# A change to a kernel

A Trainium2 kernel in raw Bass for eight cores. Each change is traced through the code before it is run; then its result is given, and at the end why.

## The inputs

From the reference program:

~~~python
kernel_name = 'mk_seq_postln_d1_jaxref_2048_8fdde7'
def setup_inputs(seed: int = 0):
    np.random.seed(seed)
    _w = jnp.asarray
    def _L0_attn_setup():
        import jax, jax.numpy as jnp
        import numpy as np
        import math
        H = 16
        DN = 128
        DR = 64
        DV = 128
        ROPE_BASE = 10000.0
        def _rope_cos_sin(seq_len, dim, dtype):
            inv_freq = 1.0 / ROPE_BASE ** (jnp.arange(0, dim, 2, dtype=jnp.float32) / dim)
            t = jnp.arange(seq_len, dtype=jnp.float32)
            freqs = t[:, None] * inv_freq[None, :]
            return (jnp.cos(freqs).astype(dtype), jnp.sin(freqs).astype(dtype))
        def _apply_rope(x, cos, sin):
            half = x.shape[-1] // 2
            x1, x2 = (x[..., :half], x[..., half:])
            c = cos[None, :, None, :]
            s = sin[None, :, None, :]
            return jnp.concatenate([x1 * c - x2 * s, x1 * s + x2 * c], axis=-1)
        key = jax.random.key(seed)
        ks = jax.random.split(key, 5)
        hidden = 2048
        B, S = (1, 2048)
        q_size = H * (DN + DR)
        v_size = H * DV
        std = 0.02
        return {'hidden_states': jax.random.normal(ks[0], (B, S, hidden), jnp.float32), 'Wq': jax.random.normal(ks[1], (q_size, hidden), jnp.float32) * std, 'Wk': jax.random.normal(ks[2], (q_size, hidden), jnp.float32) * std, 'Wv': jax.random.normal(ks[3], (v_size, hidden), jnp.float32) * std, 'Wo': jax.random.normal(ks[4], (hidden, v_size), jnp.float32) * std}
    _L0_attn_in = _L0_attn_setup()
    def _L0_ffn_setup():
        import jax, jax.numpy as jnp
        import numpy as np
        EPS = 1e-08
        def _quantize(w):
            gamma = jnp.mean(jnp.abs(w))
            return jnp.clip(jnp.round(w / (gamma + EPS)), -1.0, 1.0)
        def _bitlinear(x, w):
            return jnp.matmul(x, _quantize(w).T)
        key = jax.random.key(seed)
        k1, k2, k3, k4 = jax.random.split(key, 4)
        d, h = (2048, 5632)
        x = jax.random.normal(k1, (4, 2048, d), dtype=jnp.float32)
        w1 = jax.random.normal(k2, (h, d), dtype=jnp.float32)
        w2 = jax.random.normal(k3, (h, d), dtype=jnp.float32)
        w3 = jax.random.normal(k4, (d, h), dtype=jnp.float32)
        return {'x': x, 'w1': w1, 'w2': w2, 'w3': w3}
    _L0_ffn_in = _L0_ffn_setup()
    _d = {
        "L0_attn_hidden_states": _L0_attn_in["hidden_states"],
        "L0_attn_Wq": _L0_attn_in["Wq"],
        "L0_attn_Wk": _L0_attn_in["Wk"],
        "L0_attn_Wv": _L0_attn_in["Wv"],
        "L0_attn_Wo": _L0_attn_in["Wo"],
        "L0_ffn_w1": _L0_ffn_in["w1"],
        "L0_ffn_w2": _L0_ffn_in["w2"],
        "L0_ffn_w3": _L0_ffn_in["w3"],
    }
    _x0 = _d["L0_attn_hidden_states"]
    _d["L0_attn_hidden_states"] = jax.random.normal(jax.random.fold_in(jax.random.key(seed), 1), (2, 8192, 2048), dtype=_x0.dtype)
    del _x0
    return _d
~~~

## The kernel

This version passes the check below. Parts that the changes do not touch are left out, as marked.

~~~python
import math
from contextlib import ExitStack
import numpy as np
import concourse.bass as bass
import concourse.mybir as mybir
from concourse.bass_utils import run_bass_kernel_spmd
F32 = mybir.dt.float32
BF16 = mybir.dt.bfloat16
AF = mybir.ActivationFunctionType
ALU = mybir.AluOpType
AX = mybir.AxisListType
NCORE = 8
B, S, D = 2, 8192, 2048
H, DN, DR = 16, 128, 64
QK = H * (DN + DR)
FH = 5632
TOK = 2048
SC_NOPE = 1.0 / math.sqrt(128.0)
EPS_LN = 1e-5
GAMMA_EPS = 1e-8
W_NELEM = float(FH * D)
BASE = 16512
OUT_TOK = True
def rope_perm():
    perm = list(range(2048))
    for g in range(4):
        for i in range(4):
            perm += [2048 + (4 * g + i) * 64 + r for r in range(32)]
    for g in range(4):
        for i in range(4):
            perm += [2048 + (4 * g + i) * 64 + 32 + r for r in range(32)]
    return np.asarray(perm)
def rope_tables():
    inv_freq = (np.float32(1.0) / (np.float32(10000.0) ** (
        np.arange(0, DR, 2, dtype=np.float32) / np.float32(DR)))).astype(np.float32)
    t = np.arange(S, dtype=np.float32)
    freqs = t[:, None] * inv_freq[None, :]
    cos = np.cos(freqs).astype(np.float32)
    sin = np.sin(freqs).astype(np.float32)
    c2 = np.ascontiguousarray(np.tile(cos.T, (4, 1)))
    s2 = np.ascontiguousarray(np.tile(sin.T, (4, 1)))
    return c2, s2
class Mem:
    def __init__(self, nc):
        self.nc = nc
        self.top = BASE
        self.small()
        self.stage0 = self.top
        self.proj()
        self.top = self.stage0
        self.attn()
        self.top = self.stage0
        self.oproj()
        self.ffn()
    def put(self, name, cols, dtype, rows=128):
        size = cols * (4 if dtype == F32 else 2)
        off = (self.top + 31) // 32 * 32
        assert off + size <= 229344, (name, off, size)
        self.top = off + size
        return self.nc.alloc_sbuf_tensor_at(name, [rows, cols], dtype, offset=off)[:, :]
    def at(self, name, off, cols, dtype, rows=128):
        return self.nc.alloc_sbuf_tensor_at(name, [rows, cols], dtype, offset=off)[:, :]
# ... lines 63 to 115 left out
        assert self.top <= self.attn_off, self.top
        self.attn_o = self.at("attn_o", self.attn_off, 32768, BF16)
    def oproj(self):
        self.wo = self.put("wo", 32768, BF16)
        self.y = [self.put(f"y{i}", 2048, F32) for i in range(2)]
        self.x1s = [self.put(f"x1s{i}", 2048, BF16) for i in range(2)]
        assert self.top <= self.stage0 + 32 + 90112
    def ffn(self):
        self.x1t = self.at("x1t", self.attn_off, 32768, BF16)
        self.yb = [self.at(f"yb{i}", self.attn_off + 8192 * i, 2048, F32) for i in range(8)]
        self.top = self.stage0
        self.h = self.put("h_sb", 45056, BF16)
        self.top = (self.top + 63) // 32 * 32
        w0 = self.top
        self.wf = [self.put(f"wf{i}", 2048, F32) for i in range(3)]
        w1 = self.top
        self.sgA = self.put("sgA", 2048, BF16)
        self.sgB = self.put("sgB", 2048, BF16)
        self.wq = [self.put(f"wq{i}", 2048, BF16) for i in range(4)]
        w2 = self.top
        self.sig = [self.put(f"sig{i}", 512, F32) for i in range(2)]
        self.xr = [self.at(f"xr{i}", w1 + 22528 + 1024 * i, 512, BF16) for i in range(2)]
        assert self.top <= self.attn_off, self.top
        self.w3 = [self.at("w3_0", w0, 11264, BF16), self.at("w3_1", w1, 11264, BF16)]
        assert w0 + 22528 <= w1 and w1 + 24576 <= w2
        self.yst = [self.at(f"yst{i}", w2 + 2048 * i, 512, F32) for i in range(2)]
SEMS = (
    ["init"]
    + [f"x_in{i}" for i in range(4)] + [f"w_in{i}" for i in range(24)] + ["tab_in0", "tab_in1"]
    + [f"start{i}" for i in range(4)]
    + ["pe_chain", "act_evac", "dve_evac", "dve_rope", "sq_rope", "norm_mm", "norm_max", "norm_row", "norm_red"]
    + [f"k_out{i}" for i in range(6)] + [f"v_out{i}" for i in range(8)]
    + ["gt_in0", "gt_in1", "gamma_red", "gamma_acc", "gamma_pe", "gamma_act", "gamma_dve", "mh_dve", "mh_act"]
    + ["mh_pe", "mh_bc", "kq_in0", "kq_in1", "v_in0", "v_in1", "s_ready", "s_read", "l_acc", "l_join", "av_mm",
       "l_col", "l_inv", "l_row", "l_bc", "o_evac"]
    + ["eye_in", "wo_in", "xo_in0", "xo_in1", "o_mm", "y3", "y3_bn", "y3_mv", "y3_ln", "y3_rs", "x1_norm", "x1_out0", "x1_out1", "xt_mm",
       "xt_ev"]
    + ["wf_in0", "wf_in1", "wf_in2", "sgn_act", "quant", "w3_sign", "w3_quant", "w3_out", "up_mm", "sig_act", "h_out", "w3_in0", "w3_in1", "xr_in0",
       "xr_in1", "dn_mm", "y4", "y4_out0", "y4_out1"] + [f"yb_in{i}" for i in range(8)]
    + ["y5", "y5_bn", "y5_mv", "y5_ln", "y5_rs", "y5_norm"] + [f"fin{i}" for i in range(8)]
)
GAMMA = [(i, name, r) for i, name in enumerate(("w1t", "w2t", "w3t")) for r in range(44)]
NG = len(GAMMA)
UNITS = [(1, quad, c) for quad in range(5) for c in range(4)] \
    + [(0, quad, c) for quad in range(5) for c in range(4)] \
    + [(0, quad, c) for c in range(4, 12) for quad in range(5)] \
    + [(0, quad, c) for quad in range(5) for c in range(12, 16)]
NNORM = len(UNITS)
VCHUNKS = list(range(12, 16)) + list(range(12))
GAMMA_UNIT0 = 6
def unit_tiles(quad):
    return (16, 20, 17, 21, 18, 22, 19, 23) if quad == 4 else tuple(range(4 * quad, 4 * quad + 4))
class ProjCount:
    def __init__(self):
        self.first, self.unit, self.evac = [], [], []
        self.act_after, self.pairs_after = [], []
        self.x_end, self.w_end = {}, {}
        act = pairs = 0
        for u, (q, quad, c) in enumerate(UNITS):
            self.first.append(len(self.unit))
            for j, tl in enumerate(unit_tiles(quad)):
                self.unit.append(u)
                if quad == 4:
                    pairs += j % 2
                    self.evac.append(("dve_evac", pairs if j % 2 else pairs + 1))
                else:
                    act += 1
                    self.evac.append(("act_evac", act))
                self.x_end[c] = self.w_end[(0 if q else 24) + tl] = len(self.unit)
            self.act_after.append(act)
            self.pairs_after.append(pairs)
        self.n_qk, self.act_qk = len(self.unit), act
        for i, c in enumerate(VCHUNKS):
            for _ in range(16):
                act += 1
                self.evac.append(("act_evac", act))
            self.x_end[c if c >= 12 else 16 + c] = self.n_qk + 16 * (i + 1)
        self.n = len(self.evac)
        self.act = act
P = ProjCount()
ROPE_UNITS = [u for u, (_, quad, _) in enumerate(UNITS) if quad == 4]
GAMMA_OF = {u: i for i, u in enumerate([u for u, (_, quad, _) in enumerate(UNITS) if quad < 4 and u >= GAMMA_UNIT0])}
GAMMA_V0 = len(GAMMA_OF)
def pe_proj(pe, m, s, pp):
    def norm(u):
        _, quad, _ = UNITS[u]
        b = 3072 + 512 * (u % 2)
        if quad == 4:
            pe.wait_ge(s["sq_rope"], P.pairs_after[u])
        else:
            pe.wait_ge(s["act_evac"], P.act_after[u])
        if u >= 2:
            pe.wait_ge(s["norm_max"], u - 1)
        for j in range(4):
            ps = pp[32 * j:32 * j + 32, b:b + 512]
            if quad == 4:
                ch = P.first[u] + 2 * j
                pe.matmul(ps, m.ones_bf, m.sqs[ch % 8], start=True, stop=False)
                mm = pe.matmul(ps, m.ones_bf, m.sqs[(ch + 1) % 8], start=False, stop=True)
            else:
                mm = pe.matmul(ps, m.ones_bf, m.sqs[(P.first[u] + j) % 8], start=True, stop=True)
        mm.then_inc(s["norm_mm"], 1)
    for f in range(16):
        if f % 4 == 0:
            pe.wait_ge(s[f"start{f // 4}"], 80)
        for tl in range(4):
            mm = pe.matmul(pp[:, 512 * tl:512 * tl + 512], m.w[:, tl * 2048 + f * 128:tl * 2048 + f * 128 + 128],
                           m.x[0][:, f * 512:(f + 1) * 512], start=(f == 0), stop=(f == 15))
            if f == 15:
                mm.then_inc(s["pe_chain"], 1)
    for u, (q, quad, c) in enumerate(UNITS):
        if u == 0:
            continue
        x = m.x[c % 4]
        if quad == 0 and (q or c >= 4):
            pe.wait_ge(s[f"x_in{c % 4}"], 16 * (c // 4 + (1 if c % 4 else 0)))
        for j, tl in enumerate(unit_tiles(quad)):
            ch = P.first[u] + j
            if c == 0:
                pe.wait_ge(s[f"w_in{tl}"], (16 if q else 32) - (16 if tl < 4 else 0))
            if ch >= 6:
                name, value = P.evac[ch - 6]
# ... lines 238 to 242 left out
            mm.then_inc(s["pe_chain"], 1)
            if j == 1 and u:
                norm(u - 1)
    for i, c in enumerate(VCHUNKS):
        x = m.x[c % 4]
        if c < 12:
            pe.wait_ge(s[f"x_in{c % 4}"], 16 * (c // 4 + (5 if c % 4 else 4)))
        for dvc in range(4):
            if i == 0:
                pe.wait_ge(s[f"w_in{4 * dvc}"], 48 if dvc else 32)
            for tb in range(4):
                ch = P.n_qk + 16 * i + 4 * dvc + tb
# ... lines 255 to 261 left out
                mm.then_inc(s["pe_chain"], 1)
            if i == 0 and dvc == 0:
                norm(NNORM - 1)
            if i == 15 and dvc == 0:
                pe.wait_ge(s["gamma_acc"], 3)
                pe.wait_ge(s["norm_max"], NNORM)
                pe.matmul(pp[0:1, 3072:3076], m.ones_f[:, 0:1], m.gacc, start=True, stop=True).then_inc(s["gamma_pe"], 1)
            if i == 15 and dvc == 1:
                pe.wait_ge(s["gamma_dve"], 1)
                pe.matmul(pp[:, 3584:3587], m.ones_row, m.grow[0:1, 0:3], start=True, stop=True).then_inc(
# ... lines 272 to 274 left out
NQB = 64
SUM_AT = 6
KQ_DMAS = 10
def tile_slot(QB, t):
    return QB * 32 + t + (QB - (1 if t < SUM_AT else 0) if QB else 0)
def sum_slot(QB):
    return tile_slot(QB + 1, SUM_AT) - 1 if QB + 1 < NQB else tile_slot(QB, 31) + 1
def pe_attn(pe, m, s, pp):
    pe.wait_ge(s["act_evac"], P.act)
# ... lines 284 to 299 left out
    def row_sum(QB):
        sl = sum_slot(QB)
        b = 1024 * (sl % 3)
        pe.wait_ge(s["s_read"], sl - 2)
        pe.wait_ge(s["l_join"], QB + 1)
        for j in range(4):
            for half in range(2):
                q = 512 * half + 128 * j
                mm = pe.matmul(pp[32 * j:32 * j + 32, b:b + 128], m.ones_f, m.lacc[QB % 2][:, q:q + 128],
                               start=(half == 0), stop=(half == 1))
        mm.then_inc(s["s_ready"], 1)
    for QB in range(NQB):
# ... lines 312 to 316 left out
        for t in range(0, 32, 2):
            if QB and t == SUM_AT:
                row_sum(QB - 1)
            for x in range(2):
# ... lines 321 to 346 left out
def pe_oproj(pe, m, s, pp):
    for tb in range(16):
        pe.wait_ge(s["o_evac"], 61 + tb // 4)
        for j in range(4):
            c = tb * 4 + j
            if tb == 0:
                pe.wait_ge(s["s_read"], sum_slot(NQB - 1) + 1)
                pe.wait_ge(s["wo_in"], 256)
            else:
                pe.wait_ge(s["y3"], c - 3)
            for h in range(16):
                mm = pe.matmul(pp[:, 512 * j:512 * j + 512], m.attn_o[:, h * 2048 + tb * 128:h * 2048 + tb * 128 + 128],
                               m.wo[:, h * 2048 + j * 512:h * 2048 + j * 512 + 512], start=(h == 0), stop=(h == 15))
            mm.then_inc(s["o_mm"], 1)
            if j == 2 and tb:
                pe_turn(pe, m, s, pp, tb - 1)
def pe_turn(pe, m, s, pp, tb):
    pe.wait_ge(s["x1_norm"], tb + 1)
    if tb == 0:
        pe.wait_ge(s["eye_in"], 16)
        pe.wait_ge(s["o_evac"], 64)
    for j in range(4):
        if tb:
            pe.wait_ge(s["xt_ev"], 4 * tb + j - 3)
        for i in range(4):
            k = 4 * j + i
            mm = pe.matmul(pp[:, 2048 + 512 * j + 128 * i:2048 + 512 * j + 128 * i + 128],
                           m.x1s[tb % 2][:, k * 128:(k + 1) * 128], m.eye, start=True, stop=True)
        mm.then_inc(s["xt_mm"], 1)
def pe_ffn(pe, m, s, pp):
    for fh in range(2):
        for o in range(22):
            go = fh * 22 + o
            for tc in range(4):
                u = 4 * go + tc
                b = 1024 * (u % 4)
                if u >= 4:
                    pe.wait_ge(s["h_out"], u - 3)
                else:
                    pe.wait_ge(s["xt_ev"], (16, 32, 62, 64)[tc])
                    pe.wait_ge(s["y3"], 64)
                if fh == 1 and o == 0:
                    pe.wait_ge(s["y4"], 64)
                for x in range(2):
                    if tc == 0:
                        pe.wait_ge(s["quant"], 2 * go + x + 1)
                    wq = m.wq[(2 * go + x) % 4]
                    for f in range(16):
                        mm = pe.matmul(pp[:, b + 512 * x:b + 512 * x + 512], wq[:, f * 128:(f + 1) * 128],
                                       m.x1t[:, f * 2048 + tc * 512:f * 2048 + tc * 512 + 512],
                                       start=(f == 0), stop=(f == 15))
                mm.then_inc(s["up_mm"], 1)
                if u == 0:
                    pe_turn(pe, m, s, pp, 15)
        pe.wait_ge(s["h_out"], 88 * (fh + 1))
        if fh == 0:
            for j in range(4):
                pe.wait_ge(s[f"w3_in{j % 2}"], 16 * (j // 2 + 1))
                for tb in range(16):
                    c = j * 16 + tb
                    if c >= 8:
                        pe.wait_ge(s["y4"], c - 7)
                    pe_down(pe, m, s, pp, c, tb, m.w3[j % 2])
        else:
            for hf in range(2):
                for j in range(4):
                    p = hf * 4 + j
                    pe.wait_ge(s[f"w3_in{p % 2}"], 16 * (p // 2 + 3))
                    for i in range(8):
                        c = p * 8 + i
                        if c >= 8:
                            pe.wait_ge(s["y5"], c - 7)
                        pe_down(pe, m, s, pp, c, hf * 8 + i, m.w3[p % 2])
def pe_down(pe, m, s, pp, c, tb, w3):
    b = 512 * (c % 8)
    for f in range(22):
        mm = pe.matmul(pp[:, b:b + 512], m.h[:, f * 2048 + tb * 128:f * 2048 + tb * 128 + 128],
                       w3[:, f * 512:(f + 1) * 512], start=(f == 0), stop=(f == 21))
    mm.then_inc(s["dn_mm"], 1)
def act_proj(act, m, s, pp):
    for u, (q, quad, c) in enumerate(UNITS):
        if quad == 4:
            continue
        for j in range(4):
            ch = P.first[u] + j
            ps = pp[:, 512 * (ch % 6):512 * (ch % 6) + 512]
            act.wait_ge(s["pe_chain"], ch + 1)
            if ch >= 6:
                act.wait_ge(s[f"k_out{ch % 6}"], 16 * (ch // 6))
                if P.evac[ch - 6][0] == "dve_evac":
                    act.wait_ge(s["sq_rope"], P.evac[ch - 6][1])
            if q:
                act.mul(out=m.kst[ch % 6], in_=ps, mul=SC_NOPE)
            else:
                act.copy(out=m.kst[ch % 6], in_=ps)
            if ch >= 8:
                act.wait_ge(s["norm_mm"], P.unit[ch - 8] + 1)
            act.activation(out=m.sqs[ch % 8], in_=ps, func=AF.Square, scale=SC_NOPE if q else 1.0).then_inc(
                s["act_evac"], 1)
    for i in range(16):
        v = m.vst[i % 2].rearrange("p (h k d) -> p h k d", h=16, k=4)
        for dvc in range(4):
            if i >= 2:
                act.wait_ge(s[f"v_out{4 * (i % 2) + dvc}"], 16 * (i // 2))
            for tb in range(4):
                ch = P.n_qk + 16 * i + 4 * dvc + tb
                act.wait_ge(s["pe_chain"], ch + 1)
                act.copy(out=v[:, 4 * dvc:4 * dvc + 4, tb, :],
                         in_=pp[:, 512 * (ch % 6):512 * (ch % 6) + 512].rearrange("p (h d) -> p h d", h=4)).then_inc(
                    s["act_evac"], 1)
            if i == 15 and dvc == 0:
                act.wait_ge(s["gamma_pe"], 1)
                act.copy(out=m.grow, in_=pp[0:1, 3072:3076]).then_inc(s["gamma_act"], 1)
            if i == 15 and dvc == 1:
                act.wait_ge(s["gamma_pe"], 2)
                act.copy(out=m.thr, in_=pp[:, 3584:3587]).then_inc(s["gamma_act"], 1)
# ... lines 463 to 470 left out
def act_attn(act, m, s, pp):
    act.wait_ge(s["mh_bc"], 1)
    def row_sum(QB):
        sl = sum_slot(QB)
        act.wait_ge(s["s_ready"], sl + 1)
        if QB:
            act.wait_ge(s["l_col"], 16 * QB)
        act.copy(out=m.lrow, in_=pp[:, 1024 * (sl % 3):1024 * (sl % 3) + 128]).then_inc(s["s_read"], 1)
    for QB in range(NQB):
        h = QB // 4
        for t in range(32):
            if QB and t == SUM_AT:
                row_sum(QB - 1)
            g = QB * 32 + t
# ... lines 485 to 494 left out
    def turn(tb):
        for j in range(4):
            act.wait_ge(s["xt_mm"], 4 * tb + j + 1)
            act.copy(out=m.x1t.rearrange("p (k n) -> p k n", k=16)[:, 4 * j:4 * j + 4, tb * 128:(tb + 1) * 128],
                     in_=pp[:, 2048 + 512 * j:2560 + 512 * j].rearrange("p (k n) -> p k n", k=4)).then_inc(
                s["xt_ev"], 1)
    for tb in range(16):
# ... lines 502 to 510 left out
def act_rstd(act, m, s, y, tb):
    act.wait_ge(s[y + "_mv"], tb + 1)
    if tb >= 2:
        act.wait_ge(s["x1_norm" if y == "y3" else "y5_norm"], tb - 1)
    elif y == "y5":
        act.wait_ge(s["x1_norm"], 16)
    act.activation(out=m.lnv[tb % 2], in_=m.mv[tb % 2][:, 1:2], func=AF.Ln, bias=m.eps).then_inc(s[y + "_ln"], 1)
    act.wait_ge(s[y + "_ln"], tb + 1)
    act.activation(out=m.rstd[tb % 2], in_=m.lnv[tb % 2], func=AF.Exp, scale=-0.5).then_inc(s[y + "_rs"], 1)
def act_sign(act, m, s, n):
    x, o = n % 2, n // 2
    act.wait_ge(s[f"wf_in{x}"], 16 * (o + 1))
    if n:
        act.wait_ge(s["quant"], n)
    if x == 0 and o:
        act.wait_ge(s["w3_out"], 16 * o)
    act.sign(out=m.sgA, in_=m.wf[x], bias=m.negthr[:, x:x + 1])
    act.sign(out=m.sgB, in_=m.wf[x], bias=m.thr[:, x:x + 1]).then_inc(s["sgn_act"], 1)
def act_sign3(act, m, s, o):
    act.wait_ge(s["wf_in2"], 16 * (o + 1))
    act.wait_ge(s["quant"], 2 * (o + 1))
    act.sign(out=m.sgA, in_=m.wf[2], bias=m.negthr[:, 2:3])
    act.sign(out=m.sgB, in_=m.wf[2], bias=m.thr[:, 2:3]).then_inc(s["w3_sign"], 1)
def act_ffn(act, m, s, pp):
    for fh in range(2):
        for o in range(22):
            go = fh * 22 + o
            for tc in range(4):
                u = 4 * go + tc
                act.wait_ge(s["up_mm"], u + 1)
                if u >= 2:
                    act.wait_ge(s["h_out"], u - 1)
                if fh == 1 and o == 0 and tc < 2:
                    act.wait_ge(s[f"y4_out{tc}"], 16 * 32)
                act.activation(out=m.sig[u % 2], in_=pp[:, 1024 * (u % 4):1024 * (u % 4) + 512], func=AF.Sigmoid,
                               scale=0.5).then_inc(s["sig_act"], 1)
                if tc < 2 and o < 21:
                    act_sign(act, m, s, 2 * (go + 1) + tc)
                if tc == 2 and o < 21:
                    act_sign3(act, m, s, go + 1)
        if fh == 0:
            act.wait_ge(s["dn_mm"], 64)
            act_sign(act, m, s, 44)
            act_sign(act, m, s, 45)
            act_sign3(act, m, s, 22)
    for tb in range(16):
        act_rstd(act, m, s, "y5", tb)
def dve_proj(dve, m, s, pp):
    def norm_max(u):
        q, quad, c = UNITS[u]
        col = quad * 4 + c if q else 20 + quad * 16 + c
        dve.wait_ge(s["norm_mm"], u + 1)
        dve.tensor_reduce(out=m.nmx[:, col:col + 1], in_=pp[:, 3072 + 512 * (u % 2):3584 + 512 * (u % 2)], axis=AX.X,
                          op=ALU.max).then_inc(s["norm_max"], 1)
    def gamma(gi):
        dve.wait_ge(s[f"gt_in{gi % 2}"], 16 * (gi // 2 + 1))
        dve.tensor_reduce(out=m.gpart[:, gi:gi + 1], in_=m.gt[gi % 2], axis=AX.X, op=ALU.add,
                          apply_absolute_value=True).then_inc(s["gamma_red"], 1)
    def rope(u, n_unit):
        for i in range(4):
# ... lines 571 to 598 left out
            dve.tensor_tensor(out=q2, in0=k2, in1=k2, op=ALU.mult).then_inc(s["sq_rope"], 1)
    for u, (q, quad, c) in enumerate(UNITS):
        if quad == 4:
            rope(u, ROPE_UNITS.index(u))
        if u:
            norm_max(u - 1)
        if u in GAMMA_OF:
            gamma(GAMMA_OF[u])
    norm_max(NNORM - 1)
    for n in range(NG - GAMMA_V0):
# ... lines 609 to 622 left out
    dve.tensor_scalar(out=m.negthr, in0=m.thr, scalar1=-1.0, scalar2=None, op0=ALU.mult).then_inc(s["gamma_dve"], 1)
def dve_bound(dve, m, s):
    v = m.nvals.rearrange("a (j n) -> a j n", j=4)
    dve.wait_ge(s["norm_row"], 64)
    dve.tensor_reduce(out=m.qred.rearrange("a (j q) -> a j q", j=4),
                      in_=v[:, :, 0:20].rearrange("a j (q c) -> a j q c", c=4), axis=AX.X, op=ALU.max)
    dve.tensor_reduce(out=m.kred.rearrange("a (j q) -> a j q", j=4),
                      in_=v[:, :, 20:100].rearrange("a j (q c) -> a j q c", c=16), axis=AX.X, op=ALU.max).then_inc(
        s["norm_red"], 1)
    dve.wait_ge(s["norm_red"], 1)
    for g in range(4):
        for red, at in ((m.kred, 40), (m.qred, 56)):
            mh = dve.tensor_scalar(out=m.nrow[0:1, at + 4 * g:at + 4 * g + 4],
                                   in0=red.rearrange("a (j q) -> a q j", j=4)[:, g, :],
                                   scalar1=red[0:1, 5 * g + 4:5 * g + 5], scalar2=None, op0=ALU.add)
    mh.then_inc(s["mh_dve"], 1)
    dve.wait_ge(s["mh_dve"], 1)
    dve.tensor_tensor(out=m.nrow[0:1, 72:88], in0=m.nrow[0:1, 40:56], in1=m.nrow[0:1, 56:72],
                      op=ALU.mult).then_inc(s["mh_dve"], 1)
INV_AT = 14
EVAC_AT = 22
def dve_attn(dve, m, s, pp):
    def invert(QB):
        dve.wait_ge(s["l_col"], 16 * (QB + 1))
        if QB >= 2:
            dve.wait_ge(s["l_row"], 16 * (QB - 1))
        dve.reciprocal(out=m.rcol[QB % 2], in_=m.lcol[QB % 2]).then_inc(s["l_inv"], 1)
    def join(QB):
        dve.wait_ge(s["l_acc"], 32 * (QB + 1))
        dve.tensor_tensor(out=m.lacc[QB % 2], in0=m.lacc[QB % 2], in1=m.lodd[QB % 2], op=ALU.add).then_inc(
            s["l_join"], 1)
    def evacuate(QB):
        h, q0 = QB // 4, (QB % 4) * 512
        b = 3072 + 512 * (QB % 2)
        dve.wait_ge(s["l_bc"], 16 * (QB + 1))
        dve.wait_ge(s["av_mm"], 32 * (QB + 1))
        dve.tensor_tensor(out=m.attn_o[:, h * 2048 + q0:h * 2048 + q0 + 512], in0=pp[:, b:b + 512], in1=m.rl,
                          op=ALU.mult).then_inc(s["o_evac"], 1)
    for QB in range(NQB):
        for t in range(32):
            g = QB * 32 + t
            if QB and t == 1:
                join(QB - 1)
            if QB and t == INV_AT:
                invert(QB - 1)
            if QB and t == EVAC_AT:
                evacuate(QB - 1)
            dve.wait_ge(s["s_read"], tile_slot(QB, t) + 1)
            acc = (m.lacc, m.lodd)[t % 2][QB % 2]
            if t < 2:
                if QB >= 2:
                    dve.wait_ge(s["s_ready"], sum_slot(QB - 2) + 1)
                dve.tensor_copy(out=acc, in_=m.pt[g % 4]).then_inc(s["l_acc"], 1)
            else:
                dve.wait_ge(s["l_acc"], g - 1)
                dve.tensor_tensor(out=acc, in0=acc, in1=m.pt[g % 4], op=ALU.add).then_inc(s["l_acc"], 1)
    join(NQB - 1)
    invert(NQB - 1)
    evacuate(NQB - 1)
def dve_oproj(dve, m, s, pp):
    for tb in range(16):
        y, mv, rs = m.y[tb % 2], m.mv[tb % 2], m.rstd[tb % 2]
        for j in range(4):
            c = tb * 4 + j
            sl = slice(j * 512, (j + 1) * 512)
            dve.wait_ge(s["o_mm"], c + 1)
            dve.wait_ge(s[f"xo_in{tb % 2}"], 16 * (tb // 2 + 1))
            dve.tensor_tensor(out=y[:, sl], in0=pp[:, sl], in1=y[:, sl], op=ALU.add).then_inc(s["y3"], 1)
            dve.wait_ge(s["y3"], c + 1)
            if tb >= 2:
                dve.wait_ge(s["y3_mv"], tb - 1)
            dve.bn_stats(out=m.bst[tb % 2][:, 6 * j:6 * j + 6], in_=y[:, sl]).then_inc(s["y3_bn"], 1)
        dve.wait_ge(s["y3_bn"], 4 * tb + 4)
        if tb >= 2:
            dve.wait_ge(s["x1_norm"], tb - 1)
        dve.bn_aggr(out=mv, in_=m.bst[tb % 2]).then_inc(s["y3_mv"], 1)
        dve.wait_ge(s["y3_rs"], tb + 1)
        if tb >= 2:
            dve.wait_ge(s["xt_mm"], 4 * (tb - 1))
            dve.wait_ge(s[f"x1_out{tb % 2}"], 16 * (tb // 2))
        dve.tensor_scalar(out=m.x1s[tb % 2], in0=y, scalar1=mv[:, 0:1], scalar2=rs, op0=ALU.subtract,
                          op1=ALU.mult).then_inc(s["x1_norm"], 1)
        if tb == 12:
            dve_quant(dve, m, s, 0)
        if tb == 13:
            dve_quant(dve, m, s, 1)
            dve_quant3(dve, m, s, 0)
def dve_quant(dve, m, s, n):
    dve.wait_ge(s["sgn_act"], n + 1)
    if n >= 4:
        dve.wait_ge(s["up_mm"], 4 * (n // 2 - 1))
    dve.tensor_tensor(out=m.wq[n % 4], in0=m.sgA, in1=m.sgB, op=ALU.add).then_inc(s["quant"], 1)
def dve_quant3(dve, m, s, o):
    dve.wait_ge(s["w3_sign"], o + 1)
    dve.tensor_tensor(out=m.sgA, in0=m.sgA, in1=m.sgB, op=ALU.add).then_inc(s["w3_quant"], 1)
def dve_ffn(dve, m, s, pp):
    for fh in range(2):
        for o in range(22):
            go = fh * 22 + o
            for tc in range(4):
                u = 4 * go + tc
                b = 1024 * (u % 4) + 512
                dve.wait_ge(s["sig_act"], u + 1)
                if fh == 1 and o == 0:
                    dve.wait_ge(s["dn_mm"], 64)
                dve.tensor_tensor(out=m.h[:, o * 2048 + tc * 512:o * 2048 + tc * 512 + 512], in0=pp[:, b:b + 512],
                                  in1=m.sig[u % 2], op=ALU.mult).then_inc(s["h_out"], 1)
                if tc < 2 and o < 21:
                    dve_quant(dve, m, s, 2 * (go + 1) + tc)
                if tc == 2 and o < 21:
                    dve_quant3(dve, m, s, go + 1)
        if fh == 0:
            for j in range(4):
                for tb in range(16):
                    c = j * 16 + tb
                    dve.wait_ge(s["dn_mm"], c + 1)
                    dve.wait_ge(s[f"xr_in{c % 2}"], 16 * (c // 2 + 1))
                    if c >= 2:
                        dve.wait_ge(s[f"y4_out{c % 2}"], 16 * (c // 2))
                    dve.scalar_tensor_tensor(out=m.yst[c % 2], in0=pp[:, 512 * (c % 8):512 * (c % 8) + 512], scalar=0.25,
                                             in1=m.xr[c % 2], op0=ALU.mult, op1=ALU.add).then_inc(s["y4"], 1)
            dve_quant(dve, m, s, 44)
            dve_quant(dve, m, s, 45)
            dve_quant3(dve, m, s, 22)
    for hf in range(2):
        for j in range(4):
            for i in range(8):
                c = (hf * 4 + j) * 8 + i
                tb = hf * 8 + i
                y = m.yb[i]
                sl = slice(j * 512, (j + 1) * 512)
                dve.wait_ge(s["dn_mm"], 64 + c + 1)
                dve.wait_ge(s[f"yb_in{i}"], 16 * (hf + 1))
                dve.scalar_tensor_tensor(out=y[:, sl], in0=pp[:, 512 * (c % 8):512 * (c % 8) + 512], scalar=0.25,
                                         in1=y[:, sl], op0=ALU.mult, op1=ALU.add).then_inc(s["y5"], 1)
                dve.wait_ge(s["y5"], c + 1)
                if hf:
                    dve.wait_ge(s["y5_mv"], i + 1)
                else:
                    dve.wait_ge(s["y3_mv"], 16)
                dve.bn_stats(out=m.bst[i][:, 6 * j:6 * j + 6], in_=y[:, sl]).then_inc(s["y5_bn"], 1)
                if j == 3:
                    mv, rs = m.mv[tb % 2], m.rstd[tb % 2]
                    dve.wait_ge(s["y5_bn"], c + 1)
                    if tb >= 2:
                        dve.wait_ge(s["y5_norm"], tb - 1)
                    dve.bn_aggr(out=mv, in_=m.bst[i]).then_inc(s["y5_mv"], 1)
                    dve.wait_ge(s["y5_rs"], tb + 1)
                    dve.tensor_scalar(out=y, in0=y, scalar1=mv[:, 0:1], scalar2=rs, op0=ALU.subtract,
                                      op1=ALU.mult).then_inc(s["y5_norm"], 1)
def pool_init(pool, m, s):
    for t, v in ((m.ones_bf, 1.0), (m.ones_f, 1.0), (m.ones_row, 1.0), (m.eps, EPS_LN), (m.gacc, 0.0), (m.nrow, 0.0)):
        pool.memset(t, v).then_inc(s["init"], 1)
def pool_proj(pool, m, s, d):
    def x(n):
        c = n % 16
        if n >= 4:
            pool.wait_ge(s["pe_chain"], P.x_end[n - 4])
        pool.dma_start(out=m.x[c % 4], in_=d["xc"][c * 128:(c + 1) * 128, :]).then_inc(s[f"x_in{c % 4}"], 16)
    def w(n):
        tl = n % 24
        if n >= 24:
            pool.wait_ge(s["pe_chain"], P.w_end[n - 24])
        pool.dma_start(out=m.w[:, tl * 2048:(tl + 1) * 2048],
                       in_=d["wqt" if n < 24 else "wkt"][tl * 128:(tl + 1) * 128, :]).then_inc(s[f"w_in{tl}"], 16)
    for f in range(4):
        for tl in range(4):
            pool.dma_start(out=m.w[:, tl * 2048 + f * 512:tl * 2048 + f * 512 + 512],
                           in_=d["wqt"][tl * 128:(tl + 1) * 128, f * 512:(f + 1) * 512]).then_inc(s[f"start{f}"], 16)
        pool.dma_start(out=m.x[0][:, f * 2048:(f + 1) * 2048], in_=d["xc"][0:128, f * 2048:(f + 1) * 2048]).then_inc(
            s[f"start{f}"], 16)
    for n in range(1, 4):
        x(n)
    for n in list(range(4, 24)) + list(range(24, 40)) + [24 + tl for tl in unit_tiles(4)]:
        w(n)
    for n in range(4, 16):
        x(n)
    for dvc in range(4):
        pool.wait_ge(s["pe_chain"], P.w_end[24 + 4 * dvc + 3])
        pool.dma_start(out=m.wv[:, dvc * 8192:(dvc + 1) * 8192], in_=d["wvt"][dvc * 128:(dvc + 1) * 128, :]).then_inc(
            s[f"w_in{4 * dvc}"], 16)
    for n in range(16, 28):
        x(n)
def pool_attn(pool, m, s, d):
    def rows(h):
        pool.dma_start(out=m.wo[:, h * 2048:(h + 1) * 2048], in_=d["wot"][h * 128:(h + 1) * 128, :]).then_inc(
            s["wo_in"], 16)
    pool.dma_start(out=m.eye, in_=d["eye"]).then_inc(s["eye_in"], 16)
    for i in range(4):
        pool.wait_ge(s["av_mm"], 32 * (4 * i + 2) + 8)
        rows(12 + i)
    for i in range(12):
        pool.wait_ge(s["av_mm"], 32 * (60 + i // 3) + (3, 12, 20)[i % 3])
        rows(i)
def wait_proj_stores(e, s):
    for i in range(6):
        e.wait_ge(s[f"k_out{i}"], 16 * (P.n_qk // 6))
    for i in range(8):
        e.wait_ge(s[f"v_out{i}"], 16 * 8)
def sp_proj(sp, m, s, d):
    def gamma(gi):
        _, name, r = GAMMA[gi]
        if gi >= 2:
            sp.wait_ge(s["gamma_red"], gi - 1)
        sp.dma_start(out=m.gt[gi % 2], in_=d[name][r * 128:(r + 1) * 128, :]).then_inc(s[f"gt_in{gi % 2}"], 16)
    def tables(n):
        q, _, c = UNITS[ROPE_UNITS[n]]
        for i, name in enumerate(("cscq", "cssq") if q else ("csc", "css")):
            sp.dma_start(out=m.tab[n % 2][:, 512 * i:512 * i + 512], in_=d[name][:, c * 512:(c + 1) * 512]).then_inc(
                s[f"tab_in{n % 2}"], 16)
    tables(0)
    tables(1)
    for u, (q, quad, c) in enumerate(UNITS):
        dst = d["qscr" if q else "kscr"]
        if u in GAMMA_OF:
            gamma(GAMMA_OF[u])
        for j, tl in enumerate(unit_tiles(quad)):
            ch = P.first[u] + j
            name, value = P.evac[ch]
            sp.wait_ge(s[name], value)
            sp.dma_start(out=dst[tl * 128:(tl + 1) * 128, c * 512:(c + 1) * 512], in_=m.kst[ch % 6]).then_inc(
                s[f"k_out{ch % 6}"], 16)
        if quad == 4 and ROPE_UNITS.index(u) + 2 < len(ROPE_UNITS):
            tables(ROPE_UNITS.index(u) + 2)
    for i, c in enumerate(VCHUNKS):
        v = m.vst[i % 2].rearrange("p (h n) -> p h n", h=16)
        for dvc in range(4):
            n = 4 * i + dvc
            if GAMMA_V0 + n < NG:
                gamma(GAMMA_V0 + n)
            sp.wait_ge(s["act_evac"], P.act_qk + 4 * (n + 1))
            sp.dma_start(out=d["vscr"][dvc * 512:(dvc + 1) * 512, c * 512:(c + 1) * 512].rearrange(
                "(h p) n -> p h n", p=128), in_=v[:, 4 * dvc:4 * dvc + 4, :]).then_inc(s[f"v_out{4 * (i % 2) + dvc}"], 16)
            if n == 1:
                sp.wait_ge(s["norm_max"], NNORM)
                for j in range(4):
                    sp.dma_start(out=m.nvals[0:1, NNORM * j:NNORM * (j + 1)], in_=m.nmx[32 * j:32 * j + 1, :]).then_inc(
                        s["norm_row"], 16)
            if i == 15 and dvc == 0:
                sp.wait_ge(s["v_out0"], 16 * 8)
                sp.wait_ge(s["v_out4"], 16 * 8)
                sp_values(sp, m, s, d, 0)
        if i == 13:
            for k in range(6):
                sp.wait_ge(s[f"k_out{k}"], 16 * (P.n_qk // 6))
            sp_keys(sp, m, s, d, 0)
def sp_keys(sp, m, s, d, h):
    p = h % 2
    cb = 2048 + (h // 4) * 128 + (h % 4) * 32
    kq = s[f"kq_in{p}"]
    sp.dma_start(out=m.qn[p], in_=d["qscr"][h * 128:(h + 1) * 128, :]).then_inc(kq, 16)
    for r in (0, 64):
        sp.dma_start(out=m.qr[p][r:r + 32, :], in_=d["qscr"][cb:cb + 32, :]).then_inc(kq, 16)
        sp.dma_start(out=m.qr[p][r + 32:r + 64, :], in_=d["qscr"][cb + 512:cb + 544, :]).then_inc(kq, 16)
    sp.dma_start(out=m.kn[p], in_=d["kscr"][h * 128:(h + 1) * 128, :]).then_inc(kq, 16)
    for r, k0 in ((0, 0), (64, 4096)):
        sp.dma_start(out=m.kr[p][r:r + 32, :], in_=d["kscr"][cb:cb + 32, k0:k0 + 4096]).then_inc(kq, 16)
        sp.dma_start(out=m.kr[p][r + 32:r + 64, :], in_=d["kscr"][cb + 512:cb + 544, k0:k0 + 4096]).then_inc(kq, 16)
def sp_values(sp, m, s, d, h):
    sp.dma_start(out=m.vh[h % 2], in_=d["vscr"][h * 128:(h + 1) * 128, :]).then_inc(s[f"v_in{h % 2}"], 16)
def sp_attn(sp, m, s, d):
    def head(h):
        if h >= 2:
            sp.wait_ge(s["s_ready"], tile_slot(4 * (h - 2) + 3, 31) + 1)
        sp_keys(sp, m, s, d, h)
        if h >= 2:
            sp.wait_ge(s["av_mm"], 128 * (h - 1))
        sp_values(sp, m, s, d, h)
# ... lines 891 to 895 left out
    for QB in range(NQB):
        sp.wait_ge(s["s_read"], sum_slot(QB) + 1)
        sp.dma_start(out=m.lcol[QB % 2], in_=m.lrow[0:128:32, :]).then_inc(s["l_col"], 16)
        sp.wait_ge(s["l_inv"], QB + 1)
        row = d["rscr"][QB % 2:QB % 2 + 1, :]
        sp.dma_start(out=row.rearrange("a (p n) -> (a p) n", n=4), in_=m.rcol[QB % 2]).then_inc(s["l_row"], 16)
        sp.wait_ge(s["l_row"], 16 * (QB + 1))
        if QB:
            sp.wait_ge(s["o_evac"], QB)
        sp.dma_start(out=m.rl, in_=row.broadcast_to([128, 512])).then_inc(s["l_bc"], 16)
        if QB % 4 == 3 and QB // 4 + 2 < 16:
            head(QB // 4 + 2)
def sp_oproj(sp, m, s, d):
    def load(tb):
        sp.dma_start(out=m.y[tb % 2], in_=d["xo"][tb * 128:(tb + 1) * 128, :]).then_inc(s[f"xo_in{tb % 2}"], 16)
    sp.wait_ge(s["av_mm"], 32 * NQB)
    load(0)
    load(1)
    sp_wf(sp, m, s, d, 0)
    for tb in range(16):
        sp.wait_ge(s["x1_norm"], tb + 1)
        sp.dma_start(out=d["x1scr"][tb * 128:(tb + 1) * 128, :], in_=m.x1s[tb % 2]).then_inc(s[f"x1_out{tb % 2}"], 16)
        if tb < 14:
            load(tb + 2)
        if tb == 14:
            sp_wf(sp, m, s, d, 1)
            sp_w3q(sp, m, s, d, 0)
def sp_wf(sp, m, s, d, o):
    for x, name in enumerate(("w1t", "w2t", "w3t")):
        if o:
            sp.wait_ge(s["w3_sign" if x == 2 else "sgn_act"], o if x == 2 else 2 * o - 1 + x)
        sp.dma_start(out=m.wf[x], in_=d[name][o * 128:(o + 1) * 128, :]).then_inc(s[f"wf_in{x}"], 16)
def sp_w3q(sp, m, s, d, o):
    sp.wait_ge(s["w3_quant"], o + 1)
    r0, f = o // 22 * 512, o % 22
    sp.dma_start(out=d["w3qg"][r0:r0 + 512, f * 512:(f + 1) * 512].rearrange("(j p) n -> p j n", p=128),
                 in_=m.sgA.rearrange("p (j n) -> p j n", j=4)).then_inc(s["w3_out"], 16)
def sp_w3(sp, m, s, d, fh, j, p):
    sp.dma_start(out=m.w3[p % 2], in_=d["w3qg"][(fh * 4 + j) * 128:(fh * 4 + j + 1) * 128, :]).then_inc(
        s[f"w3_in{p % 2}"], 16)
def sp_ffn(sp, m, s, d):
    def xr(c):
        j, tb = c // 16, c % 16
        sp.dma_start(out=m.xr[c % 2], in_=d["x1scr"][tb * 128:(tb + 1) * 128, j * 512:(j + 1) * 512]).then_inc(
            s[f"xr_in{c % 2}"], 16)
    def yb(tb):
        sp.dma_start(out=m.yb[tb % 8], in_=d["y2scr"][tb * 128:(tb + 1) * 128, :]).then_inc(s[f"yb_in{tb % 8}"], 16)
    for o in range(2, 22):
        sp_wf(sp, m, s, d, o)
        sp_w3q(sp, m, s, d, o - 1)
    sp_w3q(sp, m, s, d, 21)
    sp.wait_ge(s["x1_out0"], 16 * 8)
    sp.wait_ge(s["x1_out1"], 16 * 8)
    sp.wait_ge(s["w3_out"], 16 * 22)
    sp_w3(sp, m, s, d, 0, 0, 0)
    sp.wait_ge(s["up_mm"], 88)
    sp.wait_ge(s["quant"], 44)
    xr(0)
    xr(1)
    sp_w3(sp, m, s, d, 0, 1, 1)
    for c in range(64):
        if c in (16, 32):
            sp.wait_ge(s["dn_mm"], c)
            sp_w3(sp, m, s, d, 0, c // 16 + 1, c // 16 + 1)
        if c == 48:
            sp.wait_ge(s["dn_mm"], c)
            sp_wf(sp, m, s, d, 22)
        j, tb = c // 16, c % 16
        sp.wait_ge(s["y4"], c + 1)
        sp.dma_start(out=d["y2scr"][tb * 128:(tb + 1) * 128, j * 512:(j + 1) * 512], in_=m.yst[c % 2]).then_inc(
            s[f"y4_out{c % 2}"], 16)
        if c + 2 < 64:
            xr(c + 2)
    for o in range(23, 44):
        sp_wf(sp, m, s, d, o)
        sp_w3q(sp, m, s, d, o - 1)
    sp_w3q(sp, m, s, d, 43)
    sp.wait_ge(s["w3_out"], 16 * 44)
    sp_w3(sp, m, s, d, 1, 0, 4)
    sp.wait_ge(s["up_mm"], 176)
    sp.wait_ge(s["y4_out0"], 16 * 32)
    sp.wait_ge(s["y4_out1"], 16 * 32)
    for tb in range(2):
        yb(tb)
    sp.wait_ge(s["quant"], 88)
    sp_w3(sp, m, s, d, 1, 1, 5)
    for tb in range(2, 8):
        yb(tb)
    for p in range(8):
        if p >= 1 and p < 7:
            sp.wait_ge(s["dn_mm"], 64 + 8 * p)
            sp_w3(sp, m, s, d, 1, (p + 1) % 4, p + 5)
        if p % 4 == 3:
            for i in range(8):
                tb = (p // 4) * 8 + i
                sp.wait_ge(s["y5_norm"], tb + 1)
                sp.dma_start(out=d["out"][tb * 128:(tb + 1) * 128, :], in_=m.yb[i]).then_inc(s[f"fin{i}"], 16)
            if p == 3:
                for i in range(8):
                    sp.wait_ge(s[f"fin{i}"], 16)
                    yb(8 + i)
    for i in range(8):
        sp.wait_ge(s[f"fin{i}"], 32)
def build_program():
    nc = bass.Bass("TRN2", target_bir_lowering=False)
    d = {}
    for name, shape in (("xc", [16 * 128, 16 * 512]), ("xo", [TOK, D]), ("eye", [128, 128]), ("wqt", [QK, D]), ("wkt", [QK, D]), ("wvt", [512, 4 * D]),
                        ("wot", [D, D]), ("w1t", [FH, D]), ("w2t", [FH, D]), ("w3t", [FH, D]), ("csc", [128, S]),
                        ("css", [128, S]), ("cscq", [128, TOK]), ("cssq", [128, TOK])):
        d[name] = nc.dram_tensor(name, shape, F32, kind="ExternalInput").ap()
    d["out"] = nc.dram_tensor("out", [TOK, D], F32, kind="ExternalOutput").ap()
    for name, shape, dt in (("kscr", [QK, S], BF16), ("vscr", [H * 128, S], BF16), ("qscr", [QK, TOK], BF16),
                            ("w3qg", [8 * 128, 22 * 512], BF16), ("x1scr", [TOK, D], BF16), ("y2scr", [TOK, D], F32),
                            ("rscr", [2, 512], F32)):
        d[name] = nc.dram_tensor(name, shape, dt, kind="Internal").ap()
    m = Mem(nc)
    with ExitStack() as stack:
        pp = stack.enter_context(nc.psum_tensor("pp", [128, 4096], F32))[:, :]
        s = {name: stack.enter_context(nc.semaphore(name)) for name in SEMS}
        with nc.Block() as block:
            @block.tensor
            def _(pe):
                pe.wait_ge(s["init"], 6)
                pe_proj(pe, m, s, pp)
                pe_attn(pe, m, s, pp)
                pe_oproj(pe, m, s, pp)
                pe_ffn(pe, m, s, pp)
            @block.scalar
            def _(act):
                act.wait_ge(s["init"], 6)
                act_proj(act, m, s, pp)
                act_attn(act, m, s, pp)
                act_oproj(act, m, s, pp)
                act_ffn(act, m, s, pp)
            @block.vector
            def _(dve):
                dve.wait_ge(s["init"], 6)
                dve_proj(dve, m, s, pp)
                dve_attn(dve, m, s, pp)
                dve_oproj(dve, m, s, pp)
                dve_ffn(dve, m, s, pp)
            @block.gpsimd
            def _(pool):
                pool_init(pool, m, s)
                pool_proj(pool, m, s, d)
                pool_attn(pool, m, s, d)
            @block.sync
            def _(sp):
                sp_proj(sp, m, s, d)
                sp_attn(sp, m, s, d)
                sp_oproj(sp, m, s, d)
                sp_ffn(sp, m, s, d)
# ... lines 1048 to 1077 left out
def kernel(L0_attn_hidden_states, L0_attn_Wq, L0_attn_Wk, L0_attn_Wv,
           L0_attn_Wo, L0_ffn_w1, L0_ffn_w2, L0_ffn_w3):
    in_maps = make_inputs(L0_attn_hidden_states, L0_attn_Wq, L0_attn_Wk,
                          L0_attn_Wv, L0_attn_Wo, L0_ffn_w1, L0_ffn_w2, L0_ffn_w3)
    nc = build_program()
    res = run_bass_kernel_spmd(nc, in_maps, core_ids=list(range(NCORE)))
    out = np.empty((B, S, D), dtype=np.float32)
    for c in range(NCORE):
        b, oq = c // 4, c % 4
        out[b, oq * TOK:(oq + 1) * TOK, :] = res.results[c]["out"]
    return out
~~~

## The check

Each version is built for the chip and then run in the instruction-level simulator with its race detector on. The run must end, and the outputs must be finite and agree with the reference within bounds. A version can fail by a data race, a semaphore race, a deadlock, NaN or inf, wrong values, a read of memory that it has not written, or a refusal by the build. The simulator fills memory that was never written with NaN and refuses most reads of bytes that still belong to an earlier tile.

## Change 1, to the kernel above

~~~diff
--- before.py
+++ after.py
@@ -162,7 +162,8 @@
     + [(0, quad, c) for quad in range(5) for c in range(12, 16)]
 NNORM = len(UNITS)
 VCHUNKS = list(range(12, 16)) + list(range(12))
-GAMMA_UNIT0 = 6
+GAMMA_UNIT0 = 12
+GAMMA_ROPE0 = 40
 def unit_tiles(quad):
     return (16, 20, 17, 21, 18, 22, 19, 23) if quad == 4 else tuple(range(4 * quad, 4 * quad + 4))
 class ProjCount:
@@ -194,7 +195,7 @@
         self.act = act
 P = ProjCount()
 ROPE_UNITS = [u for u, (_, quad, _) in enumerate(UNITS) if quad == 4]
-GAMMA_OF = {u: i for i, u in enumerate([u for u, (_, quad, _) in enumerate(UNITS) if quad < 4 and u >= GAMMA_UNIT0])}
+GAMMA_OF = {u: i for i, u in enumerate([u for u, (_, quad, _) in enumerate(UNITS) if u >= (GAMMA_UNIT0 if quad < 4 else GAMMA_ROPE0)])}
 GAMMA_V0 = len(GAMMA_OF)
 def pe_proj(pe, m, s, pp):
     def norm(u):
@@ -398,13 +399,14 @@
                 mm.then_inc(s["up_mm"], 1)
                 if u == 0:
                     pe_turn(pe, m, s, pp, 15)
-        pe.wait_ge(s["h_out"], 88 * (fh + 1))
         if fh == 0:
             for j in range(4):
                 pe.wait_ge(s[f"w3_in{j % 2}"], 16 * (j // 2 + 1))
                 for tb in range(16):
                     c = j * 16 + tb
-                    if c >= 8:
+                    if c < 8:
+                        pe.wait_ge(s["h_out"], 85 + c // 2)
+                    else:
                         pe.wait_ge(s["y4"], c - 7)
                     pe_down(pe, m, s, pp, c, tb, m.w3[j % 2])
         else:
@@ -414,7 +416,9 @@
                     pe.wait_ge(s[f"w3_in{p % 2}"], 16 * (p // 2 + 3))
                     for i in range(8):
                         c = p * 8 + i
-                        if c >= 8:
+                        if c < 8:
+                            pe.wait_ge(s["h_out"], 173 + c // 2)
+                        else:
                             pe.wait_ge(s["y5"], c - 7)
                         pe_down(pe, m, s, pp, c, hf * 8 + i, m.w3[p % 2])
 def pe_down(pe, m, s, pp, c, tb, w3):
@@ -658,6 +662,8 @@
         dve.wait_ge(s["av_mm"], 32 * (QB + 1))
         dve.tensor_tensor(out=m.attn_o[:, h * 2048 + q0:h * 2048 + q0 + 512], in0=pp[:, b:b + 512], in1=m.rl,
                           op=ALU.mult).then_inc(s["o_evac"], 1)
+    for i in range(4):
+        dve.wait_ge(s[f"v_out{i}"], 16 * 8)
     for QB in range(NQB):
         for t in range(32):
             g = QB * 32 + t
@@ -732,6 +738,7 @@
                 if tc == 2 and o < 21:
                     dve_quant3(dve, m, s, go + 1)
         if fh == 0:
+            dve.wait_ge(s["h_out"], 88)
             for j in range(4):
                 for tb in range(16):
                     c = j * 16 + tb
@@ -752,7 +759,7 @@
                 y = m.yb[i]
                 sl = slice(j * 512, (j + 1) * 512)
                 dve.wait_ge(s["dn_mm"], 64 + c + 1)
-                dve.wait_ge(s[f"yb_in{i}"], 16 * (hf + 1))
+                dve.wait_ge(s[f"yb_in{i}"], 48 if hf else 32 if j else 16)
                 dve.scalar_tensor_tensor(out=y[:, sl], in0=pp[:, 512 * (c % 8):512 * (c % 8) + 512], scalar=0.25,
                                          in1=y[:, sl], op0=ALU.mult, op1=ALU.add).then_inc(s["y5"], 1)
                 dve.wait_ge(s["y5"], c + 1)
@@ -830,9 +837,9 @@
         for i, name in enumerate(("cscq", "cssq") if q else ("csc", "css")):
             sp.dma_start(out=m.tab[n % 2][:, 512 * i:512 * i + 512], in_=d[name][:, c * 512:(c + 1) * 512]).then_inc(
                 s[f"tab_in{n % 2}"], 16)
-    tables(0)
-    tables(1)
     for u, (q, quad, c) in enumerate(UNITS):
+        if u in (8, 9):
+            tables(u - 8)
         dst = d["qscr" if q else "kscr"]
         if u in GAMMA_OF:
             gamma(GAMMA_OF[u])
@@ -938,8 +945,9 @@
         j, tb = c // 16, c % 16
         sp.dma_start(out=m.xr[c % 2], in_=d["x1scr"][tb * 128:(tb + 1) * 128, j * 512:(j + 1) * 512]).then_inc(
             s[f"xr_in{c % 2}"], 16)
-    def yb(tb):
-        sp.dma_start(out=m.yb[tb % 8], in_=d["y2scr"][tb * 128:(tb + 1) * 128, :]).then_inc(s[f"yb_in{tb % 8}"], 16)
+    def yb(tb, c0=0, c1=2048):
+        sp.dma_start(out=m.yb[tb % 8][:, c0:c1], in_=d["y2scr"][tb * 128:(tb + 1) * 128, c0:c1]).then_inc(
+            s[f"yb_in{tb % 8}"], 16)
     for o in range(2, 22):
         sp_wf(sp, m, s, d, o)
         sp_w3q(sp, m, s, d, o - 1)
@@ -975,12 +983,12 @@
     sp.wait_ge(s["up_mm"], 176)
     sp.wait_ge(s["y4_out0"], 16 * 32)
     sp.wait_ge(s["y4_out1"], 16 * 32)
-    for tb in range(2):
-        yb(tb)
+    for tb in range(8):
+        yb(tb, 0, 512)
     sp.wait_ge(s["quant"], 88)
     sp_w3(sp, m, s, d, 1, 1, 5)
-    for tb in range(2, 8):
-        yb(tb)
+    for tb in range(8):
+        yb(tb, 512, 2048)
     for p in range(8):
         if p >= 1 and p < 7:
             sp.wait_ge(s["dn_mm"], 64 + 8 * p)
~~~

### Trace

1. The diff, in order.
 - `GAMMA_UNIT0 = 12`, `GAMMA_ROPE0 = 40`, `GAMMA_OF`: moves the gamma loads and reductions between units. Touches `gt[0/1]`, `gpart`, `gt_in0/1`, `gamma_red`.
 - `pe_ffn`: drops `pe.wait_ge(s["h_out"], 88 * (fh + 1))` and adds per-chunk `h_out` waits for c < 8. Touches `m.h` and all eight PSUM banks.
 - `dve_attn`: four waits on `v_out0..3`.
 - `dve_ffn`: a wait `h_out >= 88`, and new `yb_in` thresholds 16/32/48.
 - `sp_proj`: `tables(0)` and `tables(1)` move to u = 8 and 9.
 - `sp_ffn`: `yb` takes a column range; the first eight blocks load in two pieces, both on `yb_in{tb}`.

2. Gamma counts. Units 0..19 are q=1 with quad 4 at 16..19; units 20..39 have quad 4 at 36..39; units 40..79 have it at 44, 49, ..., 79; units 80..99 at 96..99. There are 80 units with quad < 4. Less the first 12 that gives 68, plus 8 + 4 rope units from 40 on, so `GAMMA_V0` = 80. NG = 132, which leaves 52 for the value phase. SP has 64 slots there (n = 0..63, `if GAMMA_V0 + n < NG`), and DVE loops `range(NG - GAMMA_V0)` = 52. Both lists agree.

3. Can a gamma in a rope unit deadlock? SP at unit 44 waits `gamma_red >= gi - 1`, that is, the reduction that DVE makes in unit 42. SP has already issued every store through unit 43, so ACT and PE can reach unit 42's `norm`. DVE in unit 44 runs `rope`, then `norm_max(43)`, then `gamma`. SP at unit 46 waits for that reduction, after it has issued all eight stores of unit 44, the ones the six `kst` slots need for chunks 6 and 7. The consecutive units 96..99 follow the same pattern. Slot reuse stays guarded: gi overwrites `gt[gi % 2]` only after reduction gi - 2. Closed for the printed lines; the rope body and the `gt` placement are left out.

4. Tables at u = 8 and 9. First rope unit is 16, and SP issues both loads before the stores of units 8 and 9. Nothing in units 8..15 reads `tab`. Later calls `tables(n + 2)` start with unit 16, so the order on each `tab_in` is unchanged. Closed.

5. Down projection, fh = 0. The last up tiles are u = 84..87 with PSUM bases 0, 1024, 2048, 3072, so banks 0-1, 2-3, 4-5, 6-7. `pe_down` writes bank c % 8.
 - c = 0, 1 wait 85: u = 84 is finished, and DVE's `h_out` follows `sig_act`, so both readers of banks 0 and 1 are done.
 - c = 2, 3 wait 86; c = 4, 5 wait 87; c = 6, 7 wait 88. Each frees exactly its bank pair.
 - c = 8 waits `y4 >= 1`, after 88 was met at c = 6.

 Is `h` written when it is read? Chunks tb = 0..3 read columns 0..511 of each 2048 block, from tc = 0: count 85 suffices. tb = 4..7 read tc = 1 and need 86; c = 4 waits 87. tb = 8..15 come after 88. Closed.

6. Same for fh = 1: u = 172..175, 172 % 4 = 0, thresholds 173, 174, 175, 176. p = 0 takes tb = 0..7. The banks and columns match the previous step. Closed.

7. What else leaned on the removed wait? `yst` lies at `w2`, the bytes of `sig`. Formerly `dn_mm >= 1` implied `h_out` 88. The new `dve.wait_ge(s["h_out"], 88)` stands before the first `yst` write, and `sig_act >= 88` was waited for the last `h` tile, so ACT's writes and DVE's reads of `sig` are done. In fh = 1 no `yst` is written; `yb` lies over `x1t`, and SP still waits `up_mm >= 176` before it loads. ACT's later `dn_mm >= 64` and DVE's fh = 1 wait on 64 still imply 88. Closed.

8. `dve_attn` waits `v_out0..3 >= 128`. The even value of i occurs eight times (0, 2, ..., 14), so each of these semaphores ends at 8 × 16 = 128. SP issues those stores without needing anything from `dve_attn`. No cycle. Closed.

9. `yb_in` totals. For i = 0: `yb(0, 0, 512)` brings 16, `yb(0, 512, 2048)` brings 32, and `yb(8)` after `fin0 >= 16` brings 48. DVE waits 16 at hf = 0, j = 0; 32 at j = 1..3; 48 at hf = 1. The totals fit, and column slices 0..511 and 512..2047 cover the row. DMA slices of [128, 512] and [128, 1536] F32 on both sides match.

10. Can the wait for 16 be met by something other than the first piece? SP's lines are `for tb in range(8): yb(tb, 0, 512)`, then `sp.wait_ge(s["quant"], 88)`, `sp_w3(sp, m, s, d, 1, 1, 5)`, then `for tb in range(8): yb(tb, 512, 2048)`. No SP wait on any `yb_in` stands between. `quant` reaches 88 from `dve_quant` n = 87 at go = 42, tc = 1, which precedes up tile 175; SP has already waited `up_mm >= 176`. DVE's quant does not depend on `yb_in` either. So this wait says nothing about the first piece, and both pieces of block i can be outstanding together.

11. DVE's side: `dn_mm >= 65 + c` for c = 0..7 depends on `w3_in0` of the load issued before the `yb` loads and on `h_out`, never on the first `yb` piece. So `dve.wait_ge(s["yb_in0"], 16)` may run with two transfers adding to one semaphore. The Trainium skill's DMA page says that each engine's share adds its own +1, that completion is not FIFO per issuing engine, and that two DMAs in flight on one semaphore can satisfy a wait before the earlier one has landed. Eight counts of each piece would do. DVE would then read `y[:, 0:512]` partly stale.

12. Does another place in the kernel close this by the same form? `start{f}` waits 80 for all five of its DMAs, `wo_in` 256 for all sixteen, `norm_row` 64 for all four: group totals. `gt_in`, `xr_in`, `x1_out` and the old `yb_in` have a consumer between successive transfers, such as `y4` before `xr(c + 2)`. The wait for 16 out of a possible 32 has neither. The later waits for 32 and 48 are sound: 32 is the full total of both pieces, and `yb(8 + i)` follows `y5_norm` and `fin{i}`. The j = 0 finding stands.

13. Weighing. Gamma order, bank hand-over, `h` columns and `yst` aliasing close on printed waits. The open fault is the intermediate threshold on `yb_in0..7`, a structural property of the program on every schedule, though timing may often deliver right bytes. It shows first as a wait that increments of two unordered DMAs can meet, rather than as wrong numbers; the stale read of `yb` is its consequence. Forecast: the race detector reports a semaphore race on `yb_in`.

Verdict before the run: it fails with a semaphore race (chance of passing: 12 in 100).

### Result

The version failed with a semaphore race.

~~~text
SemaphoreRace: DVE (I-62933) waits for semaphore $217 yb_in0 >= 16, which can be met by SP (I-66262) (incremented it to 16) and also by SP (I-66272) (incremented it to 32): on hardware the wait may pass after either.
~~~

## Trying a fix

Step 10 of the trace found this fault and step 11 gave its consequence. The message names DVE's wait for yb_in0 >= 16 and SP's increments to 16 and to 32, the column pieces 0..511 and 512..2047. A repair must count the second pieces on another semaphore.

~~~diff
--- before.py
+++ after.py
@@ -153,5 +153,5 @@
     + ["wf_in0", "wf_in1", "wf_in2", "sgn_act", "quant", "w3_sign", "w3_quant", "w3_out", "up_mm", "sig_act", "h_out", "w3_in0", "w3_in1", "xr_in0",
        "xr_in1", "dn_mm", "y4", "y4_out0", "y4_out1"] + [f"yb_in{i}" for i in range(8)]
-    + ["y5", "y5_bn", "y5_mv", "y5_ln", "y5_rs", "y5_norm"] + [f"fin{i}" for i in range(8)]
+    + ["y5", "y5_bn", "y5_mv", "y5_ln", "y5_rs", "y5_norm", "yc_in"] + [f"fin{i}" for i in range(8)]
 )
 GAMMA = [(i, name, r) for i, name in enumerate(("w1t", "w2t", "w3t")) for r in range(44)]
@@ -760,5 +760,7 @@
                 sl = slice(j * 512, (j + 1) * 512)
                 dve.wait_ge(s["dn_mm"], 64 + c + 1)
-                dve.wait_ge(s[f"yb_in{i}"], 48 if hf else 32 if j else 16)
+                dve.wait_ge(s[f"yb_in{i}"], 16 * (hf + 1))
+                if j and not hf:
+                    dve.wait_ge(s["yc_in"], 16 * 8)
                 dve.scalar_tensor_tensor(out=y[:, sl], in0=pp[:, 512 * (c % 8):512 * (c % 8) + 512], scalar=0.25,
                                          in1=y[:, sl], op0=ALU.mult, op1=ALU.add).then_inc(s["y5"], 1)
@@ -948,5 +950,5 @@
     def yb(tb, c0=0, c1=2048):
         sp.dma_start(out=m.yb[tb % 8][:, c0:c1], in_=d["y2scr"][tb * 128:(tb + 1) * 128, c0:c1]).then_inc(
-            s[f"yb_in{tb % 8}"], 16)
+            s["yc_in" if c0 else f"yb_in{tb % 8}"], 16)
     for o in range(2, 22):
         sp_wf(sp, m, s, d, o)
~~~

Each yb_in{i} now gains 16 from the first piece, and 32 only from yb(8 + i), which follows y5_norm and fin{i} and so the earlier waits. yc_in gains exactly 8 x 16 = 128, the full group total, before columns 512..2047 are used. SP issues all eight pieces before any wait on dn_mm, so no cycle forms. One more semaphore stays below 256 if yb_in0 is number 217. The main remaining risk is a second fault in left-out lines. Chance of passing: 88 in 100.

The patched version passed the check.

The run confirms that the race is gone and that no second fault shows; the patched version was not run on a chip. The patch cures the fault but orders more than needed: at hf = 0, j = 1 block 0 waits for all eight second pieces, giving up the per-block wait. "Must count the second pieces" is false: a separate semaphore for the first pieces also serves. "Before any wait on dn_mm" overlooks SP's earlier `sp.wait_ge(s["dn_mm"], c)`; the down projection of fh = 0 meets those waits, so there is still no cycle.

## Why change 1 failed

The rule that decides the case is in the Trainium skill's DMA page: two DMAs in flight on one semaphore can fill an intermediate threshold between them before the first has landed, while the group total is safe. Before the change each block came in one whole-row load, and `yb(8 + i)` was issued after `y5_norm` and `fin{i}`, hence after DVE's wait. A chip could be harmed: DVE could add onto columns 0..511 before they have all landed. That stale read was not run.

The trace in hindsight. Steps 9 to 12 decided it, and they hold. The recount agrees: 68 + 12 = 80 gammas before the value phase and 52 in it; thresholds 85..88 and 173..176 free the right bank pairs; 128 is the total on each of `v_out0..3`. The pass settles for the simulator that the gamma moves, table moves, `h_out` hand-over and `v_out` waits are compatible with the check, since the patched version keeps them. No run tested them one by one. Step 3 rested partly on the left-out rope body and `gt` placement, as it said. The trace named no second fault, and the run showed none.

To carry over. When several DMAs add to one semaphore, as when one load is split into pieces, check whether a consumer waits for a partial total while a later DMA can already be in flight.
